# Scan layer, product-key experts, attention and capacity-routed experts in float32

A Trainium2 kernel in Tile, and a series of changes to it. Each change is traced through the code, then its result is given.

The first layer works on super-tiles of 512 tokens: `mamba` runs the convolution and the state scan, and `experts` runs product-key lookup, the residual add, the normalisation and the routing. Each step is a small function that `at` enters in `plan` under a plan time, and `PERIOD` is 68 steps, so the late steps of one super-tile interleave with the early steps of the next. TensorE fills PSUM tiles, among them the two slots of tag `q` shared by `queries`, `gelus`, `cosines`, `pairs_turned` and `up`; VectorE and ScalarE empty them, and both work in SBUF together with GpSimd, which cannot access PSUM. Tile orders accesses by each tile's history in code order, gives a slot at the first write and releases it after the last access. Attention and the expert feed-forward network follow in pools of their own.

## The inputs

The reference program's inputs, by name, type and shape:

~~~text
L0_attn_x: float32 [2, 2048, 256]
L0_attn_ln_gamma: float32 [256]
L0_attn_ln_beta: float32 [256]
L0_attn_W_in: float32 [1024, 256]
L0_attn_conv_w: float32 [512, 1, 4]
L0_attn_conv_b: float32 [512]
L0_attn_W_out: float32 [256, 512]
L0_attn_A: float32 [16, 16]
L0_attn_Bm: float32 [16, 512]
L0_attn_Cm: float32 [16, 512]
L0_ffn_Wq: float32 [256, 512]
L0_ffn_bq: float32 [512]
L0_ffn_bn_gamma: float32 [64]
L0_ffn_bn_beta: float32 [64]
L0_ffn_sub_key0: float32 [32, 32]
L0_ffn_sub_key1: float32 [32, 32]
L0_ffn_expert_down: float32 [256, 256]
L0_ffn_expert_up: float32 [256, 256]
L1_attn_Wq: float32 [256, 256]
L1_attn_bq: float32 [256]
L1_attn_Wk: float32 [256, 256]
L1_attn_bk: float32 [256]
L1_attn_Wv: float32 [256, 256]
L1_attn_bv: float32 [256]
L1_attn_Wo: float32 [256, 256]
L1_attn_bo: float32 [256]
L1_ffn_gate_w: float32 [8, 256]
L1_ffn_gate_b: float32 [8]
L1_ffn_w1: float32 [8, 256, 1024]
L1_ffn_b1: float32 [8, 1024]
L1_ffn_w2: float32 [8, 1024, 256]
L1_ffn_b2: float32 [8, 256]
~~~

## The kernel

This version passes the check below. Parts that the changes do not touch are left out, as marked.

~~~python
from contextlib import ExitStack
import numpy as np
import concourse.bass as bass
import concourse.tile as tile
from concourse import mybir
from concourse._compat import with_exitstack
F32 = mybir.dt.float32
I32 = mybir.dt.int32
AF = mybir.ActivationFunctionType
ALU = mybir.AluOpType
AX = mybir.AxisListType
PSUM = bass.MemoryType.PSUM
DRAM = bass.MemoryType.DRAM
P = 128
B, L, D = 2, 2048, 256
T = B * L
NT = T // P
SW = 512
NST = T // SW
TPS = SW // P
SPB = L // SW
EPS = 1e-5
DI, DS, DC = 512, 16, 4
NI = DI // P
TAU = 4
NBLK = SW // TAU
PERIOD, SLOT = 68.0, 17.0
ZW = 2048
NPC = 2
PH, PQ, PK = 8, 64, 32
PE_N = 256
SENT = -5.0
GONE = -1e30
AH, HD = 16, 16
NG = 2
MASKED = -1e30
LEAD = 19
E, FF, CAP = 8, 1024, 640
NF = FF // P
NC = CAP // P
PP_GAMMA, PP_BETA, PP_CW, PP_CB, PP_BQ, PP_BNG, PP_BNB, PP_RB, PP_QROW, PP_KROW, PP_B1 = 0, 2, 4, 20, 24, 28, 29, 30, 34, 35, 36
PP_N = PP_B1 + E * NF
M_ID, M_TRI, M_ONE, M_MASK, M_AVG, M_SEL = range(6)
# ... lines 44 to 75 left out
):
    nc = tc.nc
    V, S, G, PE = nc.vector, nc.scalar, nc.gpsimd, nc.tensor
    keep = ctx.enter_context(tc.tile_pool(name="keep", bufs=1))
    dram = ctx.enter_context(tc.tile_pool(name="dram", bufs=1, space=DRAM))
    x_t = x.rearrange("b (t p) d -> p (b t) d", p=P)
    out_t = out.rearrange("b (t p) d -> p (b t) d", p=P)
    xr = keep.tile([P, NT, D], F32, name="xr")
    mats = keep.tile([P, 6, P], F32, name="mats")
    pp = keep.tile([P, PP_N], F32, name="pp")
    small = keep.tile([P, 20], F32, name="small")
    nhalf = keep.tile([P, 64], F32, name="nhalf")
    gscale = keep.tile([P, NT], F32, name="gscale")
    slot_g = keep.tile([P, NT], I32, name="slot_g")
# ... lines 90 to 97 left out
    def col(c, n=1):
        return pp[:, c:c + n]
    buf = dram.tile([E * CAP, D], F32, name="buf")
    eout = dram.tile([E * CAP, D], F32, name="eout")
    def transposed(psum_pool, src, dc, tag="tp"):
        ps = psum_pool.tile([P, SW], F32, tag=tag, name="ps_tp")
        for k in range(TPS):
            PE.transpose(ps[:, k * P:(k + 1) * P], src[:, k, dc * P:(dc + 1) * P], ident)
        return ps
    with tc.tile_pool(name="xt", bufs=1) as xt:
        xnT1 = xt.tile([P, 2, T], F32, name="xnT1")
        with ExitStack() as c1:
            wp = c1.enter_context(tc.tile_pool(name="l0_w", bufs=1))
            w_in_sb = wp.tile([P, 2, 2 * DI], F32, name="w_in_sb")
            w_out_sb = wp.tile([P, NI, D], F32, name="w_out_sb")
            wq_sb = wp.tile([P, 2, PH * PQ], F32, name="wq_sb")
            down_sb = wp.tile([P, 2, PE_N], F32, name="down_sb")
            up_sb = wp.tile([P, 2, D], F32, name="up_sb")
            gate_sb = wp.tile([P, 2, E], F32, name="gate_sb")
            gb = wp.tile([P, E], F32, name="gb")
            bo_b = wp.tile([P, D], F32, name="bo_b")
            cpad = wp.tile([P, TAU, DI], F32, name="cpad")
            bw = wp.tile([P, 2, 32], F32, name="bw")
            lt = wp.tile([P, P], F32, name="lt")
            tt = wp.tile([DS, TAU, 32], F32, name="tt")
            pw = wp.tile([DS, 12, DS], F32, name="pw")
            dg = wp.tile([P, NPC, DC, P], F32, name="dg")
            kb = wp.tile([P, P], F32, name="kb")
            bn_a = wp.tile([P, 1], F32, name="bn_a")
            bn_b = wp.tile([P, NI], F32, name="bn_b")
            cnt = wp.tile([P, E], F32, name="cnt")
            s1 = wp.tile([P, NT], F32, name="s1")
            b1 = wp.tile([P, NT], F32, name="b1")
            s1p = wp.tile([P, NT], F32, name="s1p")
            s2 = wp.tile([P, NT], F32, name="s2")
            b2n = wp.tile([P, NT], F32, name="b2n")
            halo, carry = [], []
            for b in range(B):
                halo.append(wp.tile([P, NI, DC - 1], F32, name=f"halo{b}"))
                carry.append(wp.tile([DS, 1], F32, name=f"carry{b}"))
            with ExitStack() as c0:
                wk = c0.enter_context(tc.tile_pool(name="s_k", bufs=1))
                ps1 = c0.enter_context(tc.tile_pool(name="s_p1", bufs=1, space=PSUM))
                ps2 = c0.enter_context(tc.tile_pool(name="s_p2", bufs=2, space=PSUM))
                an = wk.tile([DS, 10, DS], F32, name="an")
                at = wk.tile([DS, 10, DS], F32, name="at")
                wx_sb = wk.tile([P, NI, D], F32, name="wx_sb")
                bt_sb = wk.tile([P, NI, DS], F32, name="bt_sb")
# ... lines 146 to 156 left out
                nc.scalar.dma_start(down_sb, e_down.rearrange("(c p) e -> p c e", p=P))
                nc.scalar.dma_start(up_sb, e_up.rearrange("(c p) d -> p c d", p=P))
                nc.scalar.dma_start(gate_sb, gate_w.rearrange("(c p) e -> p c e", p=P))
                nc.scalar.dma_start(gb, gate_b.partition_broadcast(P))
# ... lines 161 to 172 left out
                for i in range(2):
                    xg.append(wk.tile([P, TPS, D + 1], F32, name=f"xg{i}"))
                    G.memset(xg[i][:, :, D:], 1.0)
                psg = ps1.tile([P, D + 1], F32, name="ps_g0")
                psh = ps1.tile([P, P + 1], F32, name="ps_g1")
                mv = wk.tile([P, NT, 2], F32, name="mv")
                def gather_rows(st):
                    ts = slice(st * TPS, (st + 1) * TPS)
                    m, v = mv[:, ts, 0], mv[:, ts, 1]
                    stats = wk.tile([P, TPS, 6], F32, name="ln_stats", bufs=2)
# ... lines 183 to 195 left out
                    r2 = wk.tile([P, TPS], F32, name="r2", bufs=2)
# ... lines 197 to 208 left out
                def small_mm(lhsT, rhs, dst):
                    ps = ps2.tile([P, SW], F32, tag="h", name="ps_h")
                    n = rhs.free_size()
                    PE.matmul(ps[:DS, :n], lhsT, rhs, start=True, stop=True)
                    V.tensor_copy(dst, ps[:DS, :n])
                def flat(a):
                    return a.rearrange("p a b -> p (a b)")
                def powers():
                    t4 = wk.tile([DS, TAU, 32], F32, name="t4")
                    id32 = wk.tile([DS, 32], F32, name="id32")
# ... lines 219 to 236 left out
                    ps = ps1.tile([P, SW], F32, tag="mm", name="ps_mm")
# ... lines 238 to 246 left out
                    ps = ps1.tile([P, SW], F32, tag="mm", name="ps_mm")
# ... lines 248 to 265 left out
                kn = wk.tile([P, P], F32, name="kn")
                kt = wk.tile([P, P], F32, name="kt")
                k2 = wk.tile([P, 1], F32, name="k2")
                G.memset(kn, 0.0)
                for q, src in enumerate((key0, key1, key0, key1)):
                    nc.sync.dma_start(kn[q * PK:(q + 1) * PK, q * PK:(q + 1) * PK], src)
                V.tensor_tensor(kt, kn, kn, ALU.mult)
                V.tensor_reduce(k2, kt, AX.X, ALU.add)
# ... lines 274 to 276 left out
                ps = ps1.tile([P, SW], F32, tag="mm", name="ps_mm")
                PE.transpose(ps[:, :P], kn, ident)
                V.tensor_copy(kb, ps[:, :P])
                gm = wk.tile([P, 2, D + 1], F32, name="gm")
                V.tensor_scalar(gm[:, 0, :], psg, 1.0 / T, None, ALU.mult)
                V.tensor_scalar(gm[:, 1, P:], psh, 1.0 / T, None, ALU.mult)
                ps = ps1.tile([P, SW], F32, tag="mm", name="ps_mm")
                PE.transpose(ps[:, :P], gm[:, 0, P:D], ident)
                V.tensor_copy(gm[:, 1, 0:P], ps[:, :P])
                wgw = wk.tile([P, 2, PH * PQ], F32, name="wgw")
                for o in range(2):
                    ps = ps2.tile([P, SW], F32, tag="h", name="ps_gw")
# ... lines 289 to 293 left out
                psm = ps1.tile([P, 2 * NI], F32, tag="st", name="ps_st")
# ... lines 295 to 305 left out
                mq = wk.tile([P, 2 * NI], F32, name="mq")
                acc1 = wk.tile([P, 4], F32, name="acc1")
                dev = wk.tile([P, NI], F32, name="dev")
# ... lines 309 to 314 left out
                ps = ps1.tile([P, 2 * NI], F32, tag="st", name="ps_st")
                PE.matmul(ps[:, 0:1], mats[:, M_AVG, :], acc1[:, 0:1], start=True, stop=True)
                mean = wk.tile([P, 1], F32, name="mean")
# ... lines 318 to 322 left out
                ps = ps1.tile([P, 2 * NI], F32, tag="st", name="ps_st")
# ... lines 324 to 331 left out
            wk = c1.enter_context(tc.tile_pool(name="l0_k", bufs=1))
            ps1 = c1.enter_context(tc.tile_pool(name="l0_p1", bufs=1, space=PSUM))
            ps2 = c1.enter_context(tc.tile_pool(name="l0_p2", bufs=2, space=PSUM))
            NG16 = PH * 2
            sc2 = []
            for i in range(2):
                sc2.append(wk.tile([P, NG16, PK + 4], F32, name=f"sc{i}"))
# ... lines 339 to 341 left out
            def at(t, f, *args):
                plan.append((t, len(plan), f, args))
            def mamba(st, t0):
# ... lines 345 to 347 left out
                def affine(dst, src, k, bias, scale):
                    t = st * TPS + k
                    S.activation(dst[:, k, :], src[:, k, :], AF.Identity, bias=bias[:, t:t + 1], scale=scale[:, t:t + 1])
                def rows_twice(k):
                    if k == 0:
                        h["xn2"] = wk.tile([P, TPS, D], F32, tag="xn", name="xn2")
                        h["xn2T"] = wk.tile([P, 2, SW], F32, name="xn2T")
                    affine(h["xn2"], rows, k, b2n, s2)
                def rows_twice_turned(dc):
                    ps = transposed(ps1, h["xn2"], dc)
                    S.activation(
                        h["xn2T"][:, dc, :], ps, AF.Identity, bias=col(PP_BETA + dc), scale=col(PP_GAMMA + dc)
                    )
                def rows_once(k):
                    if k == 0:
                        h["xn"] = wk.tile([P, TPS, D], F32, tag="xn", name="xn")
                        xnTs[st] = wk.tile([P, 2, SW], F32, name="xnT")
                    affine(h["xn"], rows, k, b1, s1)
                def rows_once_turned(dc):
                    ps = transposed(ps1, h["xn"], dc)
                    S.copy(xnTs[st][:, dc, :], ps)
                def inputs():
                    pv = ps1.tile([P, SW], F32, tag="sm", name="ps_v")
                    for dc in range(2):
                        for i in range(TAU):
                            g = 32 * (TAU - 1 - i)
                            PE.matmul(
                                pv[g:g + 32, 0:NBLK], bw[:, dc, :], h["xn2T"][:, dc, i::TAU],
                                start=(dc == 0), stop=(dc == 1),
                            )
                    h["v"] = wk.tile([P, NBLK], F32, name="v_sb")
                    V.tensor_copy(h["v"], pv[:, 0:NBLK])
                    h["xc"] = wk.tile([P, NI, SW], F32, name="xc")
                def proj(m):
                    ps = ps2.tile([P, SW], F32, tag="mm", name="ps_mm")
                    for dc in range(2):
                        PE.matmul(
                            ps, w_in_sb[:, dc, m * P:(m + 1) * P], h["xn2T"][:, dc], start=(dc == 0), stop=(dc == 1)
                        )
                    return ps
                def x_part(m):
                    xp = h["xp", m] = wk.tile([P, DC - 1 + SW], F32, name="xp", bufs=2)
                    S.copy(xp[:, 0:DC - 1], halo[b][:, m, :])
                    ps = proj(m)
                    S.copy(xp[:, DC - 1:], ps)
                    S.copy(halo[b][:, m, :], xp[:, SW:])
                def conv_pe(m):
                    ps = h["cp", m] = ps2.tile([P, SW], F32, tag="mm", name="ps_mm")
                    xp = h["xp", m]
                    for k in range(DC):
                        PE.matmul(ps, dg[:, m, k, :], xp[:, k:k + SW], start=(k == 0), stop=(k == DC - 1))
                    S.activation(h["xc"][:, m, :], ps, AF.Sigmoid, bias=col(PP_CB + m))
                def conv_pe_end(m):
                    xc = h["xc"][:, m, :]
                    V.scalar_tensor_tensor(xc, h["cp", m], col(PP_CB + m), xc, ALU.add, ALU.mult)
                def conv_dve(m, k):
                    w = PP_CW + DC * m
                    xp = h["xp", m]
                    if k == 0:
                        acc = h["acc", m] = wk.tile([P, SW], F32, name="acc", bufs=2)
                        V.tensor_scalar(acc, xp[:, DC - 1:], col(w + DC - 1), col(PP_CB + m), ALU.mult, ALU.add)
                    else:
                        acc = h["acc", m]
                        V.scalar_tensor_tensor(acc, xp[:, k - 1:k - 1 + SW], col(w + k - 1), acc, ALU.mult, ALU.add)
                def conv_dve_end(m):
                    S.activation(h["xc"][:, m, :], h["acc", m], AF.Sigmoid)
                    G.tensor_tensor(h["xc"][:, m, :], h["acc", m], h["xc"][:, m, :], ALU.mult)
                def ends():
                    hx = h["hx"] = wk.tile([DS, NBLK + 1], F32, name="hx")
                    ps = ps1.tile([P, SW], F32, tag="sm", name="ps_e")
                    PE.matmul(ps[:DS, 0:NBLK], lt[:, 0:DS], h["v"], start=True, stop=True)
                    V.tensor_copy(hx[:, 0:1], carry[b])
                    V.tensor_copy(hx[:, 1:], ps[:DS, 0:NBLK])
                def scan_round(r):
                    d, n, hx = 4 ** r, NBLK + 1, h["hx"]
                    ps = ps1.tile([P, SW], F32, tag="sm", name="ps_h")
                    js = [j for j in (1, 2, 3) if j * d < n]
                    for j in js:
                        PE.matmul(
                            ps[:DS, j * d:n], pw[:, 3 * r + j - 1, :], hx[:, 0:n - j * d],
                            start=(j == 1), stop=(j == js[-1]),
                        )
                    V.tensor_tensor(hx[:, d:], hx[:, d:], ps[:DS, d:n], ALU.add)
                def states():
                    hx = h["hx"]
                    V.tensor_copy(carry[b], hx[:, NBLK:])
                    ps = ps1.tile([P, SW], F32, tag="sm", name="ps_s")
                    PE.matmul(ps[:, 0:NBLK], lt, h["v"], start=True, stop=False)
                    PE.matmul(
                        ps[:, 0:NBLK], tt.rearrange("p a b -> p (a b)"), hx[:, 0:NBLK], start=False, stop=True
                    )
                    h["s"] = wk.tile([P, NBLK], F32, name="s_sb")
                    V.tensor_copy(h["s"], ps[:, 0:NBLK])
                def z_part(m):
                    h["sz", m] = wk.tile([P, SW], F32, name="sz", bufs=2)
                    S.activation(h["sz", m], proj(NI + m), AF.Sigmoid)
                def y_part(m):
                    ps = h["y", m] = ps1.tile([P, TAU, NBLK], F32, tag="y", name="ps_y")
                    for i in range(TAU):
                        PE.matmul(ps[:, i, :], cpad[:, i, m * P:(m + 1) * P], h["s"], start=True, stop=True)
                def y_end(m):
                    xc = h["xc"][:, m, :]
                    y3 = xc.rearrange("p (k i) -> p k i", i=TAU)
                    V.tensor_tensor(y3, h["y", m].rearrange("p i k -> p k i"), y3, ALU.add)
                    G.tensor_tensor(xc, xc, h["sz", m], ALU.mult)
                def rows_sum(k):
                    affine(rows, rows, k, b1, s1p)
                def out(n):
                    ps = h["o", n] = ps2.tile([P, 2, D], F32, tag="mm", name="ps_o")
                    for k in range(2):
                        c0 = (2 * n + k) * P
                        for m in range(NI):
                            PE.matmul(
                                ps[:, k, :], h["xc"][:, m, c0:c0 + P], w_out_sb[:, m, :],
                                start=(m == 0), stop=(m == NI - 1),
                            )
                def out_end(n):
                    V.tensor_tensor(rows[:, 2 * n:2 * n + 2, :], rows[:, 2 * n:2 * n + 2, :], h["o", n], ALU.add)
# ... lines 466 to 473 left out
                for m, t in enumerate((4.5, 8, 13, 19)):
                    at(t0 + t, x_part, m)
                    if m < NPC:
                        at(t0 + t + 3, conv_pe, m)
                        at(t0 + t + 6, conv_pe_end, m)
# ... lines 479 to 490 left out
                for n in range(TPS // 2):
                    at(t0 + 56 + 4 * n, out, n)
                    at(t0 + 60.5 + 4 * n, out_end, n)
            xnTs = {}
            def experts(st, t0):
                tok = slice(st * SW, (st + 1) * SW)
                rows = xr[:, st * TPS:(st + 1) * TPS, :]
                h = {}
                def queries(m):
                    if m == 0:
                        h["qn"] = wk.tile([P, NI, SW], F32, name="qn", bufs=2)
                    ps = ps2.tile([P, SW], F32, tag="q", name="ps_q")
                    for dc in range(2):
                        PE.matmul(
                            ps, wq_sb[:, dc, m * P:(m + 1) * P], xnTs[st][:, dc, :], start=(dc == 0), stop=(dc == 1)
                        )
                    h["sq", m] = wk.tile([P, SW], F32, name="sq", bufs=2)
                    S.activation(h["sq", m], ps, AF.Square, bias=bn_b[:, m:m + 1], scale=bn_a)
                    S.activation(h["qn"][:, m, :], ps, AF.Identity, bias=bn_b[:, m:m + 1], scale=bn_a)
                def norms(m):
                    if m == 0:
                        h["psn"] = ps1.tile([P, TPS, NG16], F32, tag="ms", name="ps_ms")
                    sq = h.pop(("sq", m))
                    for k in range(TPS):
                        PE.matmul(
                            h["psn"][:, k, 4 * m:4 * m + 4], sq[:, k * P:(k + 1) * P], ones4, start=True, stop=True
                        )
                def norms_end():
                    h["rn"] = wk.tile([P, TPS, NG16], F32, name="rn")
                    V.tensor_scalar(h["rn"], h["psn"], 1e-24, None, ALU.max)
                def norms_root(k):
                    G.tensor_tensor(h["rn"][:, k, :], h["rn"][:, k, :], nhalf[:, :NG16], ALU.pow)
                def gelus(ec):
                    if ec == 0:
                        h["gl"] = wk.tile([P, 2, SW], F32, name="gl", bufs=2)
                    ps = ps2.tile([P, SW], F32, tag="q", name="ps_q")
                    for dc in range(2):
                        PE.matmul(
                            ps, down_sb[:, dc, ec * P:(ec + 1) * P], xnTs[st][:, dc, :], start=(dc == 0), stop=(dc == 1)
                        )
                    S.activation(h["gl"][:, ec, :], ps, AF.Gelu)
                def cosines(k):
                    ps = h["sc", k] = ps2.tile([P, SW], F32, tag="q", name="ps_q")
                    for m in range(NI):
                        PE.matmul(
                            ps[:, m * P:(m + 1) * P], h["qn"][:, m, k * P:(k + 1) * P], kb, start=True, stop=True
                        )
                def cosines_end(k):
                    V.tensor_tensor(
                        sc2[k % 2][:, :, 0:PK],
                        h["sc", k].rearrange("p (g k) -> p g k", k=PK),
                        h["rn"][:, k, :].unsqueeze(2).to_broadcast([P, NG16, PK]),
                        ALU.mult,
                    )
                def largest(k, n):
                    if n == 0:
                        h["m8"] = wk.tile([P, NG16, 8], F32, name="m8", bufs=2)
                    for g in range(4 * n, 4 * n + 4):
                        V.max(h["m8"][:, g, :], sc2[k % 2][:, g, 0:PK])
                def exponentials(k):
                    h["ex"] = wk.tile([P, NG16, PK], F32, name="ex", bufs=2)
                    h["e8"] = wk.tile([P, NG16, 4], F32, name="e8", bufs=2)
                    h["mr"] = wk.tile([P, NG16, PK + 4], F32, name="mr", bufs=2)
                    G.memset(h["m8"][:, :, 4:8], SENT)
                    S.activation(h["ex"], sc2[k % 2][:, :, 0:PK], AF.Exp)
                    S.activation(h["e8"], h["m8"][:, :, 0:4], AF.Exp)
                def replaced(k, n):
                    for g in range(4 * n, 4 * n + 4):
                        V.match_replace(
                            out=h["mr"][:, g, :], in_to_replace=h["m8"][:, g, :], in_values=sc2[k % 2][:, g, :],
                            imm_value=GONE,
                        )
                def weights(k):
                    ex = h["ex"]
                    V.scalar_tensor_tensor(ex, h["mr"][:, :, 0:PK], GONE / 10, ex, ALU.is_lt, ALU.mult)
                    sums = wk.tile([P, NG16], F32, name="sums", bufs=2)
                    V.tensor_reduce(sums, h["e8"], AX.X, ALU.add)
# ... lines 568 to 570 left out
                    t1 = wk.tile([P, PH], F32, name="t1", bufs=2)
                    h["tail"] = wk.tile([P, 1], F32, name="tail", bufs=2)
# ... lines 573 to 575 left out
                    h["e0"] = wk.tile([P, PH, 8], F32, name="e0", bufs=2)
                    V.tensor_tensor(r2[:, :, 0], r2[:, :, 0], r2[:, :, 1], ALU.mult)
                    V.tensor_tensor(
                        h["e0"], e4[:, :, 0, 0:8], r2[:, :, 0].unsqueeze(2).to_broadcast([P, PH, 8]), ALU.mult
                    )
                def products(k, n):
                    hs = slice(n * PH // 2, (n + 1) * PH // 2)
                    prod = wk.tile([P, PH // 2, 8, PK], F32, name="prod", bufs=4)
                    V.tensor_tensor(
                        prod,
                        h["e0"][:, hs, :].unsqueeze(3).to_broadcast([P, PH // 2, 8, PK]),
                        h["e4"][:, hs, 1, :].unsqueeze(2).to_broadcast([P, PH // 2, 8, PK]),
                        ALU.mult,
                    )
                    h["pf", k, n] = prod.rearrange("p h a b -> p h (a b)")
                def folded(k):
                    pf = h["pf", k, 0]
                    G.tensor_tensor(pf, pf, h["pf", k, 1], ALU.add)
                    G.tensor_tensor(pf[:, 0:2], pf[:, 0:2], pf[:, 2:4], ALU.add)
                    G.tensor_tensor(pf[:, 0, PE_N - 1:], pf[:, 0, PE_N - 1:], h["tail"], ALU.add)
                def pairs_turned(k):
                    ps = h["pt", k] = ps2.tile([P, 2, P], F32, tag="q", name="ps_q")
                    for ec in range(2):
                        for n in range(2):
                            PE.matmul(
                                ps[:, ec, :], h["pf", k, 0][:, n, ec * P:(ec + 1) * P], ident,
                                start=(n == 0), stop=(n == 1),
                            )
                def pairs_end(k):
                    here = slice(k * P, (k + 1) * P)
                    if k % 2 == 0:
                        h["cT"] = wk.tile([P, 2, 2 * P], F32, name="cT", bufs=2)
                    V.tensor_tensor(h["cT"][:, :, (k % 2) * P:(k % 2 + 1) * P], h["pt", k], h["gl"][:, :, here], ALU.mult)
                def up(n):
                    ps = h["up", n] = ps2.tile([P, 2, D], F32, tag="q", name="ps_o")
                    for k in range(2):
                        for ec in range(2):
                            PE.matmul(
                                ps[:, k, :], h["cT"][:, ec, k * P:(k + 1) * P], up_sb[:, ec, :], start=(ec == 0), stop=(ec == 1)
                            )
                def up_end(n):
                    V.tensor_tensor(rows[:, 2 * n:2 * n + 2, :], rows[:, 2 * n:2 * n + 2, :], h["up", n], ALU.add)
                    if n == 0:
                        h["stats"] = wk.tile([P, TPS, 6], F32, name="ln_stats")
                        h["lm"] = wk.tile([P, TPS, 2], F32, name="ln_mv")
                    for k in range(2 * n, 2 * n + 2):
                        V.bn_stats(h["stats"][:, k, :], rows[:, k, :])
                        V.bn_aggr(h["lm"][:, k, :], h["stats"][:, k, :])
                def scales():
                    ls = h["ls"] = wk.tile([P, 2, TPS], F32, name="ln_s")
                    lm = h["lm"]
                    G.tensor_scalar(ls[:, 0, :], lm[:, :, 1], EPS, None, ALU.add)
                    G.tensor_tensor(ls[:, 0, :], ls[:, 0, :], nhalf[:, :TPS], ALU.pow)
                    G.tensor_tensor(ls[:, 1, :], lm[:, :, 0], ls[:, 0, :], ALU.mult)
                    G.tensor_scalar(ls[:, 1, :], ls[:, 1, :], -1.0, None, ALU.mult)
                def normalised(k):
                    if k == 0:
                        h["xn1"] = wk.tile([P, TPS, D], F32, name="xn1")
                    ls = h["ls"]
                    S.activation(
                        h["xn1"][:, k, :], rows[:, k, :], AF.Identity, bias=ls[:, 1, k:k + 1], scale=ls[:, 0, k:k + 1]
                    )
                def with_bias():
                    G.tensor_tensor(rows, rows, bo_b.unsqueeze(1).to_broadcast([P, TPS, D]), ALU.add)
                def normalised_turned(dc):
                    ps = transposed(ps1, h["xn1"], dc)
                    S.copy(xnT1[:, dc, tok], ps)
                def gates():
                    h["pg"] = ps1.tile([P, TPS, E], F32, tag="ms", name="ps_ms")
                    for k in range(TPS):
                        c0 = st * SW + k * P
                        for dc in range(2):
                            PE.matmul(
                                h["pg"][:, k, :], xnT1[:, dc, c0:c0 + P], gate_sb[:, dc, :],
                                start=(dc == 0), stop=(dc == 1),
                            )
                def over_e(a):
                    return a.unsqueeze(2).to_broadcast([P, TPS, E])
                def over_t(a):
                    return a.unsqueeze(1).to_broadcast([P, TPS, E])
                def chosen():
                    lg = wk.tile([P, TPS, E], F32, name="lg")
                    r1 = wk.tile([P, TPS], F32, name="r1")
                    oh = h["oh"] = wk.tile([P, TPS, E], F32, name="oh")
                    el = h["el"] = wk.tile([P, TPS, E], F32, name="el")
# ... lines 661 to 667 left out
                def chosen_exp():
                    S.activation(h["el"], h["el"], AF.Exp)
                def counted():
                    pc = h["pc"] = ps1.tile([P, 2, TPS, E], F32, tag="ms", name="ps_ms")
                    oh_f = h["oh"].rearrange("p k e -> p (k e)")
                    for n, m in enumerate((M_TRI, M_ONE)):
                        PE.matmul(pc[:, n].rearrange("p k e -> p (k e)"), mats[:, m, :], oh_f, start=True, stop=True)
                def placed(n):
                    pc, oh = h["pc"], h["oh"]
                    if n == 0:
                        tp = h["tp"] = wk.tile([P, TPS], F32, name="tp")
                        V.tensor_reduce(tp, h["el"], AX.X, ALU.add)
                        V.reciprocal(tp, tp)
                        base = h["base"] = wk.tile([P, TPS, E], F32, name="base")
# ... lines 682 to 687 left out
                    kp = wk.tile([P, TPS, E], F32, name="kp")
# ... lines 689 to 692 left out
                    kept = wk.tile([P, TPS], F32, name="kept")
                    slot = wk.tile([P, TPS], F32, name="slot")
# ... lines 695 to 701 left out
                    slot_s = h["slot_s"] = wk.tile([P, TPS], I32, name="slot_s", bufs=2)
                    V.tensor_copy(slot_s, slot)
                def sent():
                    for k in range(TPS):
                        G.indirect_dma_start(
                            buf, bass.IndirectOffsetOnAxis(ap=h["slot_s"][:, k:k + 1], axis=0), h["xn1"][:, k, :], None,
                            bounds_check=E * CAP - 1, oob_is_err=False,
                        )
                for m in range(NI):
                    at(t0 + 31.5 + 3 * m, queries, m)
                    at(t0 + 35.5 + 3 * m, norms, m)
                at(t0 + 45.5, norms_end)
                for ec in range(2):
                    at(t0 + 43.5 + 3 * ec, gelus, ec)
                for k in range(TPS):
                    t = t0 + 53 + SLOT * k
# ... lines 718 to 730 left out
                for n in range(TPS // 2):
                    t = t0 + 53 + SLOT * (2 * n + 1) + 23
                    at(t, up, n)
                    at(t + 2.5, up_end, n)
                t = t0 + 53 + SLOT * 3 + 29
# ... lines 736 to 751 left out
            ET = mybir.EngineType
# ... lines 753 to 755 left out
        with ExitStack() as c3:
            wp = c3.enter_context(tc.tile_pool(name="a_w", bufs=1))
            qk = c3.enter_context(tc.tile_pool(name="a_qk", bufs=3))
            wk = c3.enter_context(tc.tile_pool(name="a_k", bufs=1))
            ps_s = c3.enter_context(tc.tile_pool(name="a_s", bufs=2, space=PSUM))
            ps_m = c3.enter_context(tc.tile_pool(name="a_m", bufs=3, space=PSUM))
            ps1 = c3.enter_context(tc.tile_pool(name="a_1", bufs=1, space=PSUM))
            wr_sb = wp.tile([P, 2, 4, P], F32, name="wr_sb")
            wv_sb = wp.tile([P, 2, D], F32, name="wv_sb")
            wo_sb = wp.tile([P, NG, D], F32, name="wo_sb")
            bv_b = wp.tile([P, D], F32, name="bv_b")
# ... lines 767 to 772 left out
            NKT = L // P
            VW = 8 * (HD + 1) + 15
            mpads = []
            for i in range(2):
                mpads.append(wp.tile([P, TPS, P], F32, name=f"mpad{i}"))
                G.memset(mpads[i], 0.0)
            mask_w = wp.tile([P, SW], F32, name="mask_w")
# ... lines 780 to 788 left out
            SPU = len(scores_of) // len(units)
            qT, kT, va, mx, av, pt = {}, {}, {}, {}, {}, {}
            ctx_sb, av_sb, cT = {}, {}, {}
            def bank(shape):
                return ps_m.tile(shape, F32, tag="p1", name="ps_p1")
            qk_d = dram.tile([B, 2, 2, P, L], F32, name="qk_d")
            held = [[], []]
            for n in range(3):
                for i, (rows, row) in enumerate((("qT", None), ("kT", PP_KROW))):
                    t = qk.tile([P, L], F32, name=f"{rows}{n}", bufs=1)
# ... lines 799 to 802 left out
            def begin_unit(b, g):
                va[b, g] = qk.tile([P, NKT, VW], F32, tag="va", name="va", bufs=2)
                G.memset(va[b, g], 1.0)
            rope = {}
            def project(b, c, i, o):
                here = slice(c * SW, (c + 1) * SW)
                tok = slice(b * L + c * SW, b * L + (c + 1) * SW)
                if (i, o) == (0, 0):
                    rope["tab"] = wk.tile([P, 3, SW], F32, name="tab")
# ... lines 812 to 818 left out
                if o == 0:
                    rope["rot"] = wk.tile([P, 2, SW], F32, name="rot", bufs=2)
                    V.scalar_tensor_tensor(rope["rot"], both, bias, tab[:, 0:2, :], ALU.add, ALU.mult)
                else:
                    rot = rope["rot"]
                    t2 = wk.tile([P, 2, SW], F32, name="t2")
                    V.scalar_tensor_tensor(t2, both, bias, tab[:, 1:3, :], ALU.add, ALU.mult)
                    G.tensor_tensor(rot, rot, t2, ALU.subtract)
                    nc.sync.dma_start(qk_d[b, i].rearrange("z p l -> p z l")[:, :, here], rot)
            def fetch(u, c0, c1):
                b, g, z = units[u]
                here = slice(c0 * SW, c1 * SW)
                for i, d in enumerate((qT, kT)):
                    d[u] = held[i][u % 3]
                    for j in range(4):
                        r = (4 * g + j) * HD
                        nc.sync.dma_start(d[u][32 * j:32 * j + HD, here], qk_d[b, i, z, r:r + HD, here])
            def values(b, g, c):
                ps = bank([P, TPS, P])
                for k in range(TPS):
                    c0 = b * L + c * SW + k * P
                    for dc in range(2):
                        PE.matmul(
                            ps[:, k, :], xnT1[:, dc, c0:c0 + P], wv_sb[:, dc, g * P:(g + 1) * P],
                            start=(dc == 0), stop=(dc == 1),
                        )
# ... lines 845 to 852 left out
            def largest(n, j):
                u, qt, kc = largest_of[n]
                nk = qt // TPS + 1
                if (u, qt) not in mx:
                    mx[u, qt] = wk.tile([P, 4, SPB], F32, name="mx", bufs=3)
                w = SW if kc < nk - 1 else (qt % TPS + 1) * P
                r = slice(32 * j, 32 * j + 32)
                ps = bank([P, SW])
                PE.matmul(
                    ps[:, :w], qT[u][r, qt * P:(qt + 1) * P], kT[u][r, kc * SW:kc * SW + w], start=True, stop=True
                )
                return ps, w
            def reduced(n, j, ps, w):
                u, qt, kc = largest_of[n]
                to = mx[u, qt][:, j, kc:kc + 1]
                if kc == qt // TPS:
                    V.tensor_tensor_reduce(
                        out=ps[:, :w], in0=ps[:, :w], in1=mask_w[:, SW - w:], scale=1.0, scalar=2 * MASKED,
                        op0=ALU.add, op1=ALU.max, accum_out=to,
                    )
                else:
                    V.tensor_reduce(to, ps[:, :w], AX.X, ALU.max)
            def row_done(n):
                u, qt, kc = largest_of[n]
                if kc == qt // TPS:
                    m = mpads[(u * SPB + qt // TPS) % 2]
                    V.tensor_reduce(
                        m[:, qt % TPS].rearrange("p (j r) -> p j r", r=32)[:, :, HD],
                        mx.pop((u, qt))[:, :, :kc + 1], AX.X, ALU.max, negate=True,
                    )
            def into_queries(u, qb):
                m = mpads[(u * SPB + qb) % 2]
                ps = bank([P, SW])
                for k in range(TPS):
                    PE.transpose(ps[:, k * P:(k + 1) * P], m[:, k, :], ident)
                here = slice(qb * SW, (qb + 1) * SW)
                V.scalar_tensor_tensor(qT[u][:, here], qT[u][:, here], col(PP_QROW), ps, ALU.mult, ALU.add)
            def scores(n, jj):
                u, qb, kt = scores_of[n]
                c0 = max(0, kt - TPS * qb) * P
                ps = ps_s.tile([P, 2, SW], F32, tag="s", name="ps_s")
                for i in range(2):
                    r = slice(32 * (2 * jj + i), 32 * (2 * jj + i) + 32)
                    PE.matmul(
                        ps[:, i, c0:], kT[u][r, kt * P:(kt + 1) * P], qT[u][r, qb * SW + c0:(qb + 1) * SW],
                        start=True, stop=True,
                    )
                return ps
            def exps(n, jj, ps):
                u, qb, kt = scores_of[n]
                c0 = max(0, kt - TPS * qb) * P
                p = pt[n, jj] = wk.tile([P, 2, SW], F32, name="pt", bufs=4)
                S.activation(p[:, :, c0:], ps[:, :, c0:], AF.Exp, scale=HD ** -0.5)
                if kt >= TPS * qb:
                    G.affine_select(
                        out=p[:, :, c0:c0 + P], in_=p[:, :, c0:c0 + P], pattern=[[0, 2], [1, P]],
                        compare_op=ALU.is_ge, fill=0.0, base=0, channel_multiplier=-1,
                    )
            def weighted(n):
                u, qb, kt = scores_of[n]
                b, g, z = units[u]
                c0 = max(0, kt - TPS * qb) * P
                if kt == 0:
                    av[u, qb] = ps1.tile([P, SW], F32, tag="av", name="ps_av")
                for j in range(4):
                    v0 = (4 * z + j) * (HD + 1)
                    PE.matmul(
                        av[u, qb][32 * j:32 * j + 32, c0:], va[b, g][:, kt, v0:v0 + 32], pt[n, j // 2][:, j % 2, c0:],
                        start=(kt == 0), stop=(kt == TPS * (qb + 1) - 1),
                    )
                del pt[n, 0], pt[n, 1]
            def taken(u, qb):
                av_sb[u, qb] = wk.tile([P, SW], F32, name="av_sb", bufs=2)
                S.copy(av_sb[u, qb], av.pop((u, qb)))
            def divided(u, qb):
                b, g, z = units[u]
                if z == 0 and qb == 0:
                    ctx_sb[b, g] = wk.tile([P, NKT, 2, 4 * HD], F32, name="ctx_sb")
# ... lines 931 to 934 left out
                rd = wk.tile([P, TPS, 4], F32, name="rd", bufs=2)
# ... lines 936 to 942 left out
            def turned(u, qb):
                b, g, z = units[u]
                ps = bank([P, SW])
                for k in range(TPS):
                    PE.transpose(
                        ps[:, k * P:(k + 1) * P],
                        ctx_sb[b, g][:, qb * TPS + k].rearrange("p z d -> p (z d)"), ident,
                    )
                cT[u, qb] = wk.tile([P, SW], F32, name="cT")
                S.copy(cT[u, qb], ps)
            def added(u, qb, h):
                b, g, z = units[u]
                t0 = b * NKT + qb * TPS + 2 * h
                ps = bank([P, 2, D])
                for k in range(2):
                    PE.matmul(
                        ps[:, k, :], cT[u, qb][:, (2 * h + k) * P:(2 * h + k + 1) * P], wo_sb[:, g, :],
                        start=True, stop=True,
                    )
                V.tensor_tensor(xr[:, t0:t0 + 2, :], xr[:, t0:t0 + 2, :], ps, ALU.add)
            more = {}
            def after(step, f, *args):
                more.setdefault(step, []).append((f, args))
# ... lines 966 to 993 left out
            with tc.manual_schedule(engines={mybir.EngineType.PE}):
                for f, args in more.pop(-LEAD - 1):
                    f(*args)
                for n in range(-LEAD, n_all + 8):
# ... lines 998 to 1011 left out
                    for f, args in more.pop(n, ()):
                        f(*args)
                assert not more and not pt and not av
    with ExitStack() as c4:
        wp = c4.enter_context(tc.tile_pool(name="e_w", bufs=2))
        wk = c4.enter_context(tc.tile_pool(name="e_k", bufs=2))
        ps2 = c4.enter_context(tc.tile_pool(name="e_p", bufs=2, space=PSUM))
        HC = CAP // 2
        b2_b = wp.tile([P, E, D], F32, name="b2_b", bufs=1)
        nc.scalar.dma_start(b2_b.rearrange("p e d -> p (e d)"), b2.rearrange("e d -> (e d)").partition_broadcast(P))
        for e in range(E):
            xe = wk.tile([P, NC, D], F32, name="xe")
            nc.sync.dma_start(xe, buf[e * CAP:(e + 1) * CAP, :].rearrange("(c p) d -> p c d", p=P))
            w1_sb = wp.tile([P, 2, FF], F32, name="w1_sb")
            w2_sb = wp.tile([P, NF, D], F32, name="w2_sb")
            nc.sync.dma_start(w1_sb, w1[e].rearrange("(c p) f -> p c f", p=P))
            nc.sync.dma_start(w2_sb, w2[e].rearrange("(c p) d -> p c d", p=P))
            xeT = wk.tile([P, 2, CAP], F32, name="xeT")
            for dc in range(2):
                for c0, n in ((0, 4), (4, 1)):
                    ps = ps2.tile([P, SW], F32, tag="tp", name="ps_tp")
                    for k in range(n):
                        PE.transpose(ps[:, k * P:(k + 1) * P], xe[:, c0 + k, dc * P:(dc + 1) * P], ident)
                    V.tensor_copy(xeT[:, dc, c0 * P:(c0 + n) * P], ps[:, :n * P])
            hT = wk.tile([P, NF, CAP], F32, name="hT")
            for f in range(NF):
                ps = ps2.tile([P, 2, SW], F32, tag="h", name="ps_h")
# ... lines 1039 to 1048 left out
            eo = wk.tile([P, NC, D], F32, name="eo")
            for c in range(NC):
                ps = ps2.tile([P, D], F32, tag="eo", name="ps_eo")
# ... lines 1052 to 1057 left out
        for t in range(NT):
            gt = wk.tile([P, D], F32, name="gt", bufs=4)
# ... lines 1060 to 1086 left out
def _by_unit(a):
    a = a.reshape(a.shape[:-1] + (2, NG, 4 * HD))
    return np.swapaxes(a, -3, -2).reshape(a.shape[:-3] + (D,))
def _layout(i):
# ... lines 1091 to 1098 left out
    pp[:, PP_BNG] = np.tile(i["L0_ffn_bn_gamma"], 2)
    pp[:, PP_BNB] = np.tile(i["L0_ffn_bn_beta"], 2)
# ... lines 1101 to 1138 left out
def kernel(**inputs):
# ... lines 1140 to 1143 left out
    for name, a in _layout({k: np.asarray(v) for k, v in inputs.items()}).items():
        a = np.ascontiguousarray(a)
        arrays[f"in_{name}"] = a
        args[name] = nc.dram_tensor(f"in_{name}", a.shape, mybir.dt.from_np(a.dtype), kind="ExternalInput").ap()
    args["out"] = nc.dram_tensor("out_x", (B, L, D), F32, kind="ExternalOutput").ap()
# ... lines 1149 to 1153 left out
~~~

## The check

Each version is built for the chip and then run in the instruction-level simulator with its race detector on. The run must end, and the outputs must be finite and agree with the reference within bounds. A version can fail by a data race (a PSUM bank conflict among them), a semaphore race, a deadlock, NaN or inf, wrong values, a read of memory that it has not written, or a refusal by the build. The simulator fills memory that was never written with NaN and refuses most reads of bytes that still belong to an earlier tile. Tile gives a tile its slot at its first write; tiles of one tag take their slots in the order in which the code first writes them, while other ready work may be reordered; a deadlock over slots is found when the kernel is built.

## Change 1, to the kernel above

~~~diff
--- before.py
+++ after.py
@@ -498,7 +498,7 @@
                 h = {}
                 def queries(m):
                     if m == 0:
-                        h["qn"] = wk.tile([P, NI, SW], F32, name="qn", bufs=2)
+                        h["qn"] = wk.tile([P, NI, SW], F32, name="qn")
                     ps = ps2.tile([P, SW], F32, tag="q", name="ps_q")
                     for dc in range(2):
                         PE.matmul(
@@ -714,7 +714,7 @@
                 for ec in range(2):
                     at(t0 + 43.5 + 3 * ec, gelus, ec)
                 for k in range(TPS):
-                    t = t0 + 53 + SLOT * k
+                    t = t0 + 50 + SLOT * k
                     at(t0 + 46 + 3 * k, norms_root, k)
                     at(t - 2, cosines, k)
                     at(t, cosines_end, k)
~~~

The change gives `qn` one buffer instead of two and starts each row tile's chain from `cosines` 3 steps earlier, leaving `up` and `scales` where they were. Two things are to be checked: whether the last `cosines` of one super-tile is planned before the next super-tile's `queries` first writes `qn`, and whether `norms_root(k)` has finished row k of `rn` before `cosines_end(k)` reads it.

`queries(0)` makes `h["qn"]`, and its Identity `S.activation` first writes it at t0 + 31.5. Super-tiles stand 68 steps apart, so the next tile's first write is at t0 + 99.5. The readers are the matmuls of `cosines(k)` at `t - 2` with t = t0 + 50 + 17k, which gives t0 + 48, 65, 82 and 99. `queries(3)` at t0 + 40.5 has filled the last quarter before the first of them. The last reader stands half a step ahead of the next first write, so when that write waits for the only slot, every access it waits for is already in the plan before it.

`norms(3)` at t0 + 44.5 completes `psn`, and `norms_end` at 45.5 writes all rows of `rn`. `norms_root(k)` then updates row k on GpSimd at 46, 49, 52 and 55. `cosines_end(k)` reads row k on VectorE at 50, 67, 84 and 101. Every root precedes its reader, by 4 steps for k = 0 and more for the others, so Tile sees a read after a write and places the wait.

Verdict: it passes the check.

Result: the version passed the check.

## Change 2, on top of change 1

~~~diff
--- before.py
+++ after.py
@@ -729,10 +729,10 @@
                     at(t + 20, pairs_turned, k)
                     at(t + 21.5, pairs_end, k)
                 for n in range(TPS // 2):
-                    t = t0 + 53 + SLOT * (2 * n + 1) + 23
+                    t = t0 + 50 + SLOT * (2 * n + 1) + 23
                     at(t, up, n)
                     at(t + 2.5, up_end, n)
-                t = t0 + 53 + SLOT * 3 + 29
+                t = t0 + 50 + SLOT * 3 + 29
                 at(t, scales)
                 for k in range(TPS):
                     at(t + 3 + 0.5 * k, normalised, k)
~~~

The change moves `up`, `up_end`, `scales` and the steps timed from `scales` 3 plan steps earlier, in line with the earlier `cosines` chain. Two things are to be checked: whether both `pairs_end` calls that fill a `cT` tile are planned before the `up(n)` that reads it, and whether every row of `lm` is written by `up_end` before `scales` reads it.

`pairs_end(k)` stands at `t + 21.5` with t = t0 + 50 + 17k, hence at t0 + 71.5, 88.5, 105.5 and 122.5. An even k makes a new `cT` and writes columns 0:128; the odd k after it writes 128:256. `up(n)` now stands at t0 + 50 + 17(2n + 1) + 23, that is 90 and 124. `up(0)` follows both 71.5 and 88.5 and precedes 105.5, where `h["cT"]` is bound to the second tile. `up(1)` follows 105.5 and 122.5. Every column read therefore has an earlier writer in the same tile, and Tile makes the matmuls wait for the VectorE writes.

`up_end(0)` at 92.5 runs `V.bn_aggr` for rows 0 and 1 of `lm`, and `up_end(1)` at 126.5 for rows 2 and 3. `scales` stands at t0 + 50 + 51 + 29 = t0 + 130 and reads `lm[:, :, 1]` and `lm[:, :, 0]`, all four rows, 3.5 steps after the last write. The next super-tile first writes the single `lm` slot in `up_end(0)` at t0 + 160.5, after that read.

Verdict: it passes the check.

Result: the version passed the check.

## Change 3, on top of change 2

~~~diff
--- before.py
+++ after.py
@@ -714,7 +714,7 @@
                 for ec in range(2):
                     at(t0 + 43.5 + 3 * ec, gelus, ec)
                 for k in range(TPS):
-                    t = t0 + 50 + SLOT * k
+                    t = t0 + 53 + SLOT * k
                     at(t0 + 46 + 3 * k, norms_root, k)
                     at(t - 2, cosines, k)
                     at(t, cosines_end, k)
~~~

The change moves each row tile's chain from `cosines` to `pairs_end` 3 plan steps later, leaving `up`, `scales` and the single-buffered `qn` as they are. Two things are to be checked: whether `pairs_end(2 * n + 1)` is planned before the `up(n)` that reads its half of `cT`, and whether the last `cosines` precedes the next super-tile's first write of `qn`.

With t = t0 + 53 + 17k, `pairs_end` stands at t0 + 74.5, 91.5, 108.5 and 125.5. `up(n)` is still timed from 50: 50 + 17 + 23 = 90 for n = 0 and 124 for n = 1. At t0 + 90 only `pairs_end(0)` has been issued, so columns 0:128 of the first `cT` are written. The k = 1 matmuls of `up(0)` read `h["cT"][:, ec, k * P:(k + 1) * P]`, columns 128:256. Their writer, `pairs_end(1)`, comes 1.5 steps later in code order, so the read has no write to wait for and that write is instead held behind it. In the first super-tile those bytes of `cT` were never written; a chip would multiply whatever SBUF held. `up(1)` at 124 against `pairs_end(3)` at 125.5 repeats the fault later.

`cosines(3)` at t0 + 102 does follow the next `queries(0)` at 99.5. That step holds one `q` slot, `cosines(3)` is the next `q` user and takes the other, reads the old `qn` and frees it. No circle forms there; the unwritten read of `cT` decides.

Verdict: it reads memory that it has not written, or goes out of bounds.

Result: the version read memory that it had not written, or went out of bounds.

~~~text
RuntimeError: Attempt to read data for sbuf tensor cT_1011 (id: 118) accessed memory that's uninitialized
~~~

## Change 4, on top of change 2

~~~diff
--- before.py
+++ after.py
@@ -351,7 +351,7 @@
                 def rows_twice(k):
                     if k == 0:
                         h["xn2"] = wk.tile([P, TPS, D], F32, tag="xn", name="xn2")
-                        h["xn2T"] = wk.tile([P, 2, SW], F32, name="xn2T")
+                        h["xn2T"] = wk.tile([P, 2, SW], F32, name="xn2T", bufs=2)
                     affine(h["xn2"], rows, k, b2n, s2)
                 def rows_twice_turned(dc):
                     ps = transposed(ps1, h["xn2"], dc)
@@ -361,7 +361,7 @@
                 def rows_once(k):
                     if k == 0:
                         h["xn"] = wk.tile([P, TPS, D], F32, tag="xn", name="xn")
-                        xnTs[st] = wk.tile([P, 2, SW], F32, name="xnT")
+                        xnTs[st] = wk.tile([P, 2, SW], F32, name="xnT", bufs=2)
                     affine(h["xn"], rows, k, b1, s1)
                 def rows_once_turned(dc):
                     ps = transposed(ps1, h["xn"], dc)
@@ -377,7 +377,7 @@
                             )
                     h["v"] = wk.tile([P, NBLK], F32, name="v_sb")
                     V.tensor_copy(h["v"], pv[:, 0:NBLK])
-                    h["xc"] = wk.tile([P, NI, SW], F32, name="xc")
+                    h["xc"] = wk.tile([P, NI, SW], F32, name="xc", bufs=2)
                 def proj(m):
                     ps = ps2.tile([P, SW], F32, tag="mm", name="ps_mm")
                     for dc in range(2):
@@ -475,7 +475,7 @@
                     at(t0 + t, x_part, m)
                     if m < NPC:
                         at(t0 + t + 3, conv_pe, m)
-                        at(t0 + t + 6, conv_pe_end, m)
+                        at(t0 + t + 7, conv_pe_end, m)
                     else:
                         for k in range(DC):
                             at(t0 + t + 3 + 1.5 * k, conv_dve, m, k)
@@ -522,7 +522,8 @@
                     G.tensor_tensor(h["rn"][:, k, :], h["rn"][:, k, :], nhalf[:, :NG16], ALU.pow)
                 def gelus(ec):
                     if ec == 0:
-                        h["gl"] = wk.tile([P, 2, SW], F32, name="gl", bufs=2)
+                        h["gl"] = wk.tile([P, 2, SW], F32, name="gl")
+                        h["cT"] = wk.tile([P, 2, SW], F32, name="cT")
                     ps = ps2.tile([P, SW], F32, tag="q", name="ps_q")
                     for dc in range(2):
                         PE.matmul(
@@ -580,7 +581,7 @@
                     )
                 def products(k, n):
                     hs = slice(n * PH // 2, (n + 1) * PH // 2)
-                    prod = wk.tile([P, PH // 2, 8, PK], F32, name="prod", bufs=4)
+                    prod = wk.tile([P, PH // 2, 8, PK], F32, name="prod", bufs=3)
                     V.tensor_tensor(
                         prod,
                         h["e0"][:, hs, :].unsqueeze(3).to_broadcast([P, PH // 2, 8, PK]),
@@ -603,9 +604,7 @@
                             )
                 def pairs_end(k):
                     here = slice(k * P, (k + 1) * P)
-                    if k % 2 == 0:
-                        h["cT"] = wk.tile([P, 2, 2 * P], F32, name="cT", bufs=2)
-                    V.tensor_tensor(h["cT"][:, :, (k % 2) * P:(k % 2 + 1) * P], h["pt", k], h["gl"][:, :, here], ALU.mult)
+                    V.tensor_tensor(h["cT"][:, :, here], h["pt", k], h["gl"][:, :, here], ALU.mult)
                 def up(n):
                     ps = h["up", n] = ps2.tile([P, 2, D], F32, tag="q", name="ps_o")
                     for k in range(2):
~~~

The change double-buffers `xn2T`, `xnT` and `xc`, delays `conv_pe_end`, reduces `gl` and `prod` by one buffer each, and makes `cT` one full-width tile per super-tile. Two things are to be checked: whether `up(n)` reads the columns of `cT` that belong to its own row tiles, and whether the last `pairs_end` is planned before the next super-tile's `gelus` first writes `gl`.

`pairs_end(k)` now writes `h["cT"][:, :, here]`, columns 128k to 128k + 128 of a 512-wide tile. `up(n)` still reads `k * P:(k + 1) * P` for k = 0 and 1, columns 0:256 for either n. `up(1)` would thus give row tiles 2 and 3 the sums of tiles 0 and 1. Those wrong values need a run, and the build stops before one.

The old `gl` is last read by `pairs_end(3)` at t0 + 50 + 51 + 21.5 = t0 + 122.5. The next super-tile's `gelus(0)` stands at 111.5: its matmuls fill one of two `q` slots, and its Gelu, which would empty that slot, waits for the only `gl` slot. `gelus(1)` at 114.5 fills the second `q` slot and waits for the same new tile. Third in the tag is the next `cosines(0)` at 116, with no slot left. `pairs_turned(3)` at 121 cannot pass it, because tiles of one tag are first written in order. Without `h["pt", 3]`, `pairs_end(3)` never runs, the old `gl` is never released, and the circle is closed.

Verdict: it deadlocks.

Result: the version deadlocked.

~~~text
DeadlockException: Deadlock detected!
Tile gl_1368 (needed by I-1373, InstActivation from kernel.py::532) is waiting for a slot of tag 'gl' (without tag= or offset=, a tile's tag is its name) of pool 'l0_k' (bufs=1); all of that tag's slots are held by gl_825.
Tile ps_q_1396 (needed by I-1397, InstMatmult from kernel.py::536) is waiting for a slot of tag 'q' of pool 'l0_p2' (bufs=2); all of that tag's slots are held by ps_q_1370, ps_q_1390.
If the tiles on a line above must be live at the same time, raise bufs= for their tag or give some of them another tag.
  line 1148, in kernel: with tile.TileContext(nc) as tc:
~~~

## Change 5, on top of change 1

~~~diff
--- before.py
+++ after.py
@@ -475,7 +475,7 @@
                     at(t0 + t, x_part, m)
                     if m < NPC:
                         at(t0 + t + 3, conv_pe, m)
-                        at(t0 + t + 6, conv_pe_end, m)
+                        at(t0 + t + 7, conv_pe_end, m)
                     else:
                         for k in range(DC):
                             at(t0 + t + 3 + 1.5 * k, conv_dve, m, k)
@@ -714,7 +714,7 @@
                 for ec in range(2):
                     at(t0 + 43.5 + 3 * ec, gelus, ec)
                 for k in range(TPS):
-                    t = t0 + 50 + SLOT * k
+                    t = t0 + 53 + SLOT * k
                     at(t0 + 46 + 3 * k, norms_root, k)
                     at(t - 2, cosines, k)
                     at(t, cosines_end, k)
~~~

The change delays `conv_pe_end` by one plan step and moves the chain from `cosines` to `pairs_end` 3 steps later, keeping one buffer for `qn`. Two things are to be checked: whether the two `ps_mm` slots still suffice while `conv_pe` results wait for `conv_pe_end`, and whether the last `cosines` is planned before the next super-tile's `queries` first writes `qn`.

`conv_pe(0)` takes a `mm` slot at t0 + 7.5, and `conv_pe_end(0)` now empties it at 11.5. `x_part(1)` at 8 takes the other and empties it itself with `S.copy(xp[:, DC - 1:], ps)`, so `conv_pe(1)` at 11 gets that one. From 11 to 11.5 both slots hold convolution results. `conv_pe_end(0)` asks for no slot: it reads `h["cp", m]` and the `xc` whose Sigmoid was issued with `conv_pe(0)`. It can always run and free a slot; `x_part(2)` comes at 13.

`cosines(3)` stands at t0 + 53 + 51 - 2 = t0 + 102, after the next `queries(0)` at 99.5, so the new `qn` waits for a reader planned later. `queries(0)` holds one of two `q` slots. `up(0)` at 93 is emptied by `up_end(0)` at 95.5, and no other `q` user stands between 99.5 and 102. `cosines(3)` takes the free slot, needs only the old `qn` and `kb`, and its matmuls release `qn`. `up` at 93 and 127 still follows `pairs_end` at 91.5 and 125.5.

Verdict: it passes the check.

Result: the version passed the check.

## Change 6, on top of change 2

~~~diff
--- before.py
+++ after.py
@@ -351,7 +351,7 @@
                 def rows_twice(k):
                     if k == 0:
                         h["xn2"] = wk.tile([P, TPS, D], F32, tag="xn", name="xn2")
-                        h["xn2T"] = wk.tile([P, 2, SW], F32, name="xn2T")
+                        h["xn2T"] = wk.tile([P, 2, SW], F32, name="xn2T", bufs=2)
                     affine(h["xn2"], rows, k, b2n, s2)
                 def rows_twice_turned(dc):
                     ps = transposed(ps1, h["xn2"], dc)
@@ -475,7 +475,7 @@
                     at(t0 + t, x_part, m)
                     if m < NPC:
                         at(t0 + t + 3, conv_pe, m)
-                        at(t0 + t + 6, conv_pe_end, m)
+                        at(t0 + t + 7, conv_pe_end, m)
                     else:
                         for k in range(DC):
                             at(t0 + t + 3 + 1.5 * k, conv_dve, m, k)
@@ -522,7 +522,8 @@
                     G.tensor_tensor(h["rn"][:, k, :], h["rn"][:, k, :], nhalf[:, :NG16], ALU.pow)
                 def gelus(ec):
                     if ec == 0:
-                        h["gl"] = wk.tile([P, 2, SW], F32, name="gl", bufs=2)
+                        h["gl"] = wk.tile([P, 2, SW], F32, name="gl")
+                        h["cT"] = wk.tile([P, 2, SW], F32, name="cT")
                     ps = ps2.tile([P, SW], F32, tag="q", name="ps_q")
                     for dc in range(2):
                         PE.matmul(
@@ -580,7 +581,7 @@
                     )
                 def products(k, n):
                     hs = slice(n * PH // 2, (n + 1) * PH // 2)
-                    prod = wk.tile([P, PH // 2, 8, PK], F32, name="prod", bufs=4)
+                    prod = wk.tile([P, PH // 2, 8, PK], F32, name="prod", bufs=3)
                     V.tensor_tensor(
                         prod,
                         h["e0"][:, hs, :].unsqueeze(3).to_broadcast([P, PH // 2, 8, PK]),
@@ -603,15 +604,14 @@
                             )
                 def pairs_end(k):
                     here = slice(k * P, (k + 1) * P)
-                    if k % 2 == 0:
-                        h["cT"] = wk.tile([P, 2, 2 * P], F32, name="cT", bufs=2)
-                    V.tensor_tensor(h["cT"][:, :, (k % 2) * P:(k % 2 + 1) * P], h["pt", k], h["gl"][:, :, here], ALU.mult)
+                    V.tensor_tensor(h["cT"][:, :, here], h["pt", k], h["gl"][:, :, here], ALU.mult)
                 def up(n):
                     ps = h["up", n] = ps2.tile([P, 2, D], F32, tag="q", name="ps_o")
                     for k in range(2):
+                        c0 = (2 * n + k) * P
                         for ec in range(2):
                             PE.matmul(
-                                ps[:, k, :], h["cT"][:, ec, k * P:(k + 1) * P], up_sb[:, ec, :], start=(ec == 0), stop=(ec == 1)
+                                ps[:, k, :], h["cT"][:, ec, c0:c0 + P], up_sb[:, ec, :], start=(ec == 0), stop=(ec == 1)
                             )
                 def up_end(n):
                     V.tensor_tensor(rows[:, 2 * n:2 * n + 2, :], rows[:, 2 * n:2 * n + 2, :], h["up", n], ALU.add)
@@ -708,11 +708,11 @@
                             bounds_check=E * CAP - 1, oob_is_err=False,
                         )
                 for m in range(NI):
-                    at(t0 + 31.5 + 3 * m, queries, m)
-                    at(t0 + 35.5 + 3 * m, norms, m)
-                at(t0 + 45.5, norms_end)
+                    at(t0 + 30 + 3 * m, queries, m)
+                    at(t0 + 34 + 3 * m, norms, m)
+                at(t0 + 45, norms_end)
                 for ec in range(2):
-                    at(t0 + 43.5 + 3 * ec, gelus, ec)
+                    at(t0 + 43 + 3 * ec, gelus, ec)
                 for k in range(TPS):
                     t = t0 + 50 + SLOT * k
                     at(t0 + 46 + 3 * k, norms_root, k)
~~~

The change double-buffers `xn2T`, delays `conv_pe_end`, trims `gl` and `prod`, makes `cT` full-width with matching offsets in `up`, and plans `queries`, `norms`, `norms_end` and `gelus` slightly earlier. Two things are to be checked: whether the last `cosines` precedes the next super-tile's first write of the single `qn`, and whether the last `pairs_end` precedes its first write of the single `gl`.

`queries(0)` of the next super-tile moves to t0 + 68 + 30 = t0 + 98, and `cosines(3)` stands at t0 + 50 + 51 - 2 = t0 + 99. The new `qn` thus waits for a reader planned one step later. `queries(0)` holds one `q` slot; `cosines(3)` is the next user of the tag, ahead of `queries(1)` at 101, and takes the other. It reads only the old `qn` and `kb`, so it runs and releases `qn`.

`gl` now has one slot, and its last reader is `pairs_end(3)` at t0 + 122.5. The next `gelus(0)` at 111 puts its matmul result in a `q` slot, and the Gelu that would empty it waits for the old `gl`. `gelus(1)` at 114 fills the other `q` slot and waits for the same new tile. The next `cosines(0)` at 116 then finds two of two slots held. `pairs_turned(3)` at 121 follows it in the tag's order and cannot overtake. `pairs_end(3)` lacks `h["pt", 3]`, so the old `gl` is never released, both Gelus wait for ever, and the build finds the circle.

Verdict: it deadlocks.

Result: the version deadlocked.

~~~text
DeadlockException: Deadlock detected!
Tile gl_1360 (needed by I-1365, InstActivation from kernel.py::532) is waiting for a slot of tag 'gl' (without tag= or offset=, a tile's tag is its name) of pool 'l0_k' (bufs=1); all of that tag's slots are held by gl_829.
Tile ps_q_1396 (needed by I-1397, InstMatmult from kernel.py::536) is waiting for a slot of tag 'q' of pool 'l0_p2' (bufs=2); all of that tag's slots are held by ps_q_1362, ps_q_1384.
If the tiles on a line above must be live at the same time, raise bufs= for their tag or give some of them another tag.
  line 1149, in kernel: with tile.TileContext(nc) as tc:
~~~
